# A change to a kernel

A Trainium2 kernel in Tile. Each change is traced through the code before it is run; then its result is given, and at the end why.

## The inputs

From the reference program:

~~~python
kernel_name = 'mk_xattn_ffn_d2_seqx_r8_b64c0d'
~~~

The reference program's inputs, by name, type and shape:

~~~text
x: float32 [16, 128, 256]
fside_S2_0: float32 [128]
ctx_2048: float32 [16, 128, 256]
L0_xattn_k: float32 [16, 256]
L0_ffn_W: float32 [256, 256]
L0_ffn_bias: float32 [256]
L0_ffn_rw1: float32 [64, 256]
L0_ffn_rb1: float32 [64]
L0_ffn_rw2: float32 [32, 64]
L0_ffn_rb2: float32 [32]
L0_ffn_A: float32 [16, 16, 256]
L0_ffn_B: float32 [16, 256, 16]
L0_ffn_gates: float32 [16]
L1_xattn_wq: float32 [256, 256]
L1_xattn_bq: float32 [256]
L1_xattn_wkv: float32 [512, 256]
L1_xattn_bkv: float32 [512]
L1_xattn_wp: float32 [256, 256]
L1_xattn_bp: float32 [256]
L1_ffn_router_w: float32 [32, 256]
L1_ffn_expert_bias: float32 [32]
L1_ffn_gate_w: float32 [32, 128, 256]
L1_ffn_up_w: float32 [32, 128, 256]
L1_ffn_down_w: float32 [32, 256, 128]
L1_ffn_shared_gate_w: float32 [128, 256]
L1_ffn_shared_up_w: float32 [128, 256]
L1_ffn_shared_down_w: float32 [256, 128]
~~~

## The kernel

This version passes the check below. Parts that the changes do not touch are left out, as marked.

~~~python
from contextlib import ExitStack
import concourse.bass as bass
import concourse.tile as tile
from concourse import mybir
from concourse.masks import make_identity
from concourse._compat import with_exitstack
F32 = mybir.dt.float32
U32 = mybir.dt.uint32
I32 = mybir.dt.int32
ET = mybir.EngineType
AF = mybir.ActivationFunctionType
ALU = mybir.AluOpType
AX = mybir.AxisListType
P = 128
B = 16
S = 128
# ... lines 17 to 19 left out
NF = S // NH
G = 4
NG = B // G
GT = G * S
# ... lines 24 to 26 left out
HW = 32
E1, TOPK, HID = 32, 4, 128
T = B * S
LATE = B - G
# ... lines 31 to 35 left out
ZB = 4
XW = D + 2
NO_ROW = 2 * T * TOPK
EPS = 1e-5
ROUND = 12582912.0
# ... lines 41 to 46 stand in the diff
        self.stages, self.engine, self.table = [], None, None
    def op(self, engine, ns):
        if self.t is None:
            return
        begin = self.t if engine == self.engine else self.t + self.HOP
        end = self.free_at[engine] = max(begin, self.free_at.get(engine, 0)) + ns
        if engine != "GP":
            self.t, self.engine = end, engine
# ... lines 55 to 59 left out
    def mark(self, *event, t=None):
        self.events[event] = self.t if t is None else t
    def take(self, tag, tile):
        if self.t is not None:
            done = self.banks[tag][1]
            self.open[id(tile)] = (done, len(done), tile)
            done.append(None)
    def done(self, tile):
        done, k, _ = self.open.pop(id(tile))
        done[k] = self.t
    def when(self, need):
        if isinstance(need, str):
            tag, _, n = need.partition("*")
            bufs, done = self.banks[tag]
            slots = [len(done) + i - bufs for i in range(int(n or 1))]
            times = [0 if k < 0 else done[k] if k < len(done) else None for k in slots]
            return None if None in times else max(times)
# ... lines 77 to 98 stand in the diff
            self.t = None
class Timed:
    def __init__(self, engine, key, order):
        self.engine, self.key, self.order = engine, key, order
    def __getattr__(self, name):
        call = getattr(self.engine, name)
        def told(*args, **kw):
            ins = call(*args, **kw)
            if self.order.t is not None:
                self.order.op(self.key, self.length(name, args, kw))
            return ins
        return told
    def length(self, name, args, kw):
# ... lines 112 to 121 left out
        if self.key == "PE":
# ... lines 123 to 127 left out
        if self.key == "A":
            scaled = any(not isinstance(kw.get(k, 0), (int, float)) for k in ("scale", "bias"))
            f = self.order.function(args[2].name) if name == "activation" else 0
            return f + 210 + 0.76 * n + (150 if scaled else 0)
        if self.key == "GP":
# ... lines 133 to 140 left out
def kernel_body(
# ... lines 142 to 156 left out
    wq,
# ... lines 158 to 161 left out
    wp,
# ... lines 163 to 167 left out
):
    nc = tc.nc
    order = Order()
    mark, done = order.mark, order.done
    V, A, PE, GP = [
        Timed(eng, key, order)
        for eng, key in ((nc.vector, "V"), (nc.scalar, "A"), (nc.tensor, "PE"), (nc.gpsimd, "GP"))
# ... lines 175 to 177 left out
    def open_psum(name, **banks):
# ... lines 179 to 182 left out
        order.banks = {tag: (bufs, []) for tag, bufs in banks.items()}
    def bank(tag, name):
        tile = psum["tiles"].tile([P, 512], F32, tag=tag, name=name, bufs=psum["banks"][tag])
        order.take(tag, tile)
# ... lines 187 to 190 left out
        return bank("b", name)
    def ps_c(name):
        return bank("c", name)
    open_psum("ps_conv", a=4, b=2, c=2)
# ... lines 195 to 201 stand in the diff
    ident = keep.tile([P, P], F32, name="ident")
    make_identity(nc, ident)
    flipped = keep.tile([P, P], F32, name="flipped")
    GP.memset(flipped, 0.0)
# ... lines 206 to 238 left out
    def layernorm_stats(src, n, pool, name, own=""):
        mv = pool.tile([P, n, 2], F32, tag=f"ln_mv{own}", bufs=1 if own != "" else 2, name=f"mv_{name}")
        for j in range(n):
            st = pool.tile([P, 6], F32, tag="ln_st", name=f"st_{name}_{j}", bufs=4)
            V.bn_stats(st, src[:, j, :])
            V.bn_aggr(mv[:, j, :], st)
# ... lines 245 to 250 left out
        for _ in range(3):
# ... lines 252 to 256 left out
    def normalize(dst, src, n, rs, nb):
        for j in range(n):
            A.activation(
                dst[:, j, :], src[:, j, :], AF.Identity, bias=nb[:, j : j + 1], scale=rs[:, j : j + 1]
            )
    def layernorm(dst, src, n, pool, name):
        rs, nb = layernorm_stats(src, n, pool, name)
        normalize(dst, src, n, rs, nb)
    def transpose_two(dst, src, j0, name, copy=None, bank=ps_b):
        pt = bank(f"pt_{name}_{j0}")
        ptv = pt.rearrange("p (j c s) -> p j c s", j=2, c=NC2)
        for j in range(2):
            for c in range(NC2):
                PE.transpose(ptv[:, j, c, :], src[:, j0 + j, c * P : (c + 1) * P], ident)
        (copy or evacuate)(dst[:, :, j0 : j0 + 2, :].rearrange("p c j s -> p j c s"), ptv)
    def transpose_pair(dst, src, name):
        for j0 in range(0, src.shape[1], 2):
            transpose_two(dst, src, j0, name)
    def quantize(dst, src, n, pool, name, own=""):
        am = pool.tile([P, n], F32, tag=f"q_am{own}", bufs=1 if own != "" else 2, name=f"am_{name}")
        V.tensor_reduce(am, src, AX.X, ALU.max, apply_absolute_value=True)
# ... lines 278 to 281 left out
        for j in range(n):
            V.tensor_scalar(dst[:, j, :], src[:, j, :], rs[:, j : j + 1], ROUND, ALU.mult, ALU.add)
        return sc
    def unquantize(dst, n, sc):
        for j in range(n):
            V.tensor_scalar(
                dst[:, j, :], dst[:, j, :], ROUND, sc[:, j : j + 1], ALU.subtract, ALU.mult
# ... lines 289 to 291 left out
    x1 = [keep.tile([P, G, D], F32, name=f"x1_{g}") for g in range(NG)]
    rows_i = keep.tile([P, B, TOPK], I32, name="rows_i")
    hit = keep.tile([P, B, E1], F32, name="hit")
    before = keep.tile([P, LATE + 1, E1], F32, name="before")
    V.memset(before[:, 0, :], 0.0)
    before_late = keep.tile([P, B - LATE + 1, E1], F32, name="before_late")
# ... lines 298 to 302 left out
    result_u = keep.tile([P, B, TOPK], U32, name="result_u")
    GP.iota(result_u, pattern=[[P * TOPK, B], [1, TOPK]], base=0, channel_multiplier=TOPK)
    mid_pool = tc.tile_pool(name="mid", bufs=1)
    mid = mid_pool.__enter__()
    kTs = [mid.tile([P, NC2, 2, GT], F32, name=f"kT_{i}") for i in range(2)]
    vas = [mid.tile([P, G, HEADS, HW], F32, name=f"va_{i}") for i in range(2)]
    cT = mid.tile([P, NC2, B, S], F32, name="cT")
# ... lines 310 to 312 left out
    with tc.tile_pool(name="conv", bufs=1) as cp:
        xs = []
        for g in range(NG):
            t = cp.tile([P, G, D], F32, name=f"xs_{g}")
            nc.sync.dma_start(t, x[g * G : (g + 1) * G].rearrange("b s d -> s b d"))
            xs.append(t)
        HB = B // 2
        for hf in range(2):
            cols = slice(hf * HB * S, (hf + 1) * HB * S)
            A.dma_start(cTf[:, :, cols], ctxT[:, cols].rearrange("(c p) t -> p c t", p=P))
        tt = cp.tile([P, NF, D], F32, name="tt")
        row = kpad.shape[1]
        for f in range(0, NF, 2):
            tr = cp.tile([P, 2, D], F32, tag="tr", name=f"tr_{f}", bufs=3)
            nc.sync.dma_start(tr, bass.AP(kpad.tensor, f * row, [[1, P], [row, 2], [1, D]]))
            pt = ps_c(f"ptt_{f}")
            PE.matmul(pt, flipped, tr.rearrange("p f l -> p (f l)"), start=True, stop=True)
            evacuate(tt[:, f : f + 2, :].rearrange("p f l -> p (f l)"), pt)
        skip_bc = cp.tile([P, S], F32, name="skip_bc")
        A.dma_start(skip_bc, skip.partition_broadcast(P))
        def load(src, shape, name, pool=mid, eng=None):
            t = pool.tile(shape, F32, name=name)
            (eng or nc.sync).dma_start(t, src)
# ... lines 336 to 349 left out
        bq_sb = load(bq, [P, NC2], "bq_sb")
# ... lines 351 to 357 left out
        kq = mid.tile([P, 2], F32, name="kq")
        V.tensor_scalar(kq[:, 1:2], odd, 0.25 / DH, None, ALU.mult)
        V.tensor_scalar(kq[:, 0:1], kq[:, 1:2], -1.0, 0.25, ALU.mult, ALU.add)
        bkq = mid.tile([P, NC2, 2], F32, name="bkq")
        for i in range(2):
            V.tensor_scalar(bkq[:, :, i], bk_sb, kq[:, i : i + 1], None, ALU.mult)
        zero = cp.tile([P, 2 * XW], F32, name="zero")
        GP.memset(zero, 0.0)
        for e in range(E1):
            rows = xs_dram[e * T : e * T + ZB * P]
            nc.sync.dma_start(
                rows.rearrange("(m p n) d -> p m (n d)", p=P, n=2),
# ... lines 370 to 372 left out
        vT = cp.tile([P, NC2, B, S], F32, name="vT")
        for g in range(NG):
# ... lines 375 to 377 left out
        oT = cp.tile([P, NC2, B, S], F32, name="oT")
        cube = [P, HB, NH, NH]
        for hf in range(2):
            bs = slice(hf * HB, (hf + 1) * HB)
            for f in range(NF):
                ch = slice(f * NH, (f + 1) * NH)
                kv = []
                for c in range(NC2):
                    t = cp.tile([P, 512], F32, tag=f"kv{c}", name=f"kv{c}_{hf}_{f}", bufs=3)
# ... lines 387 to 392 left out
                    kv.append(t)
                y = [ps_a(f"y{c}_{hf}_{f}") for c in range(NC2)]
# ... lines 395 to 397 left out
                for c in range(NC2):
                    pr = cp.tile([P, 512], F32, tag="pr", name=f"pr{c}_{hf}_{f}", bufs=3)
# ... lines 400 to 407 left out
            for c in range(NC2):
                flat = [P, HB, S]
                t1 = cp.tile(flat, F32, tag="sk1", name=f"sk1_{hf}_{c}", bufs=1)
                GP.tensor_tensor(t1, vT[:, c, bs, :], cT[:, c, bs, :], ALU.mult)
                GP.tensor_tensor(t1, t1, skip_bc.unsqueeze(1).to_broadcast(flat), ALU.mult)
                sk = cp.tile([P, HB * NF], F32, tag="sk", name=f"sk_{hf}_{c}", bufs=2)
# ... lines 414 to 416 left out
                t2 = cp.tile([P, HB * NF, NH], F32, tag="sk2", name=f"sk2_{hf}_{c}", bufs=1)
# ... lines 418 to 425 left out
            for b0 in range(hf * HB, (hf + 1) * HB, 2):
                po = ps_b(f"po_{b0}")
                pov = po.rearrange("p (j c l) -> p j c l", j=2, c=NC2)
                for j in range(2):
                    for c in range(NC2):
                        PE.transpose(pov[:, j, c, :], oT[:, c, b0 + j, :], ident)
                g, j0 = divmod(b0, G)
                V.tensor_tensor(
                    x1[g][:, j0 : j0 + 2, :],
                    xs[g][:, j0 : j0 + 2, :],
                    po.rearrange("p (j d) -> p j d", j=2),
# ... lines 437 to 440 left out
    def apart(ins, group, done):
        tc.declare_no_dep(ins, group=group, reason="disjoint rows")
        tc.add_to_no_dep_group(group, ins)
        done.append(ins)
    def after(ins, done):
        for d in done:
            tc.add_manual_dep(ins, d.name, sync_dep, reason="rows of all")
    at_pool = tc.tile_pool(name="at", bufs=2, reuse_waits="tile")
    gw = at_pool.__enter__()
    rt_pool = tc.tile_pool(name="rt", bufs=2, side="right", reuse_waits="tile")
    rt = rt_pool.__enter__()
# ... lines 452 to 458 left out
    acc = x1
    open_psum("ps_groups", s=3, b=2, v=1, c=2)
    def onehot(dst, idx, n, name):
        V.tensor_tensor(
            dst,
# ... lines 464 to 467 left out
    def top8(src, name, pool, own=""):
        n = src.shape[1]
        mx = pool.tile([P, n, 8], F32, tag=f"mx{own}", bufs=1 if own != "" else 2, name=f"mx_{name}")
        ix = pool.tile([P, n, 8], U32, tag=f"ix{own}", bufs=1 if own != "" else 2, name=f"ix_{name}")
        for j in range(n):
            V.max(mx[:, j, :], src[:, j, :])
            V.max_index(ix[:, j, :], mx[:, j, :], src[:, j, :])
        ixf = pool.tile([P, n, 8], F32, tag=f"ixf{own}", bufs=1 if own != "" else 2, name=f"ixf_{name}")
# ... lines 476 to 495 stand in the diff
            sc = quantize(wd, w, NC2, gw, nm, "w")
            unquantize(wd, NC2, sc)
            yield from turned(wdT[nm], wd, 0, nm)
            mark(nm)
# ... lines 500 to 529 stand in the diff
                bv_bc.rearrange("p (h d) -> p h d", d=DH),
                ALU.add,
            )
            done(pv)
        mark("k", t4)
    def prepare(g):
# ... lines 536 to 565 stand in the diff
        done(pl)
# ... lines 567 to 576 stand in the diff
        c2 = tile([P, G], "c2")
        V.tensor_tensor(c2, e2, c1, ALU.mult)
        co = tile(small, "co")
        oh = tile(small, "oh0")
        onehot(co, ixf[:, :, 0], E0, "co")
        V.tensor_tensor(co, co, c1.unsqueeze(2).to_broadcast(small), ALU.mult)
        onehot(oh, ixf[:, :, 1], E0, "oh")
        V.tensor_tensor(oh, oh, c2.unsqueeze(2).to_broadcast(small), ALU.mult)
# ... lines 585 to 591 stand in the diff
                    PE.matmul(
                        pas[j0][:, j * D : (j + 1) * D], xT[:, c, j0 + j, :], at_sb[:, c, :],
# ... lines 594 to 600 stand in the diff
                co[:, j0 : j0 + 2, :].unsqueeze(3).to_broadcast([P, 2, E0, R0]), ALU.mult,
# ... lines 602 to 608 stand in the diff
                for c in range(NC2):
# ... lines 610 to 616 stand in the diff
            )
            done(pf)
        def flat(j0):
            return wxs[j0].rearrange("p j e r -> p j (e r)")
# ... lines 621 to 623 left out
        wxTs[0] = tile([P, NC2, 2, S], "wxT")
        yield from turned(wxTs[0], flat(0), 0, f"w{g}_0")
        yield from weighted(2)
        yield from wide(0)
        wxTs[2] = tile([P, NC2, 2, S], "wxT")
        yield from turned(wxTs[2], flat(2), 0, f"w{g}_2")
# ... lines 630 to 647 stand in the diff
            for c in range(NC2):
                PE.matmul(
# ... lines 650 to 657 stand in the diff
        mark("prep", g)
    ready = {}
    QUARTERS = 4 * B
    ss, exs, pavs, ohs = {}, {}, {}, {}
    def scores():
# ... lines 663 to 669 stand in the diff
            for c in range(NC2):
                for i in range(2):
                    rows = slice((r + i) * HW, (r + i + 1) * HW)
                    PE.matmul(
                        ss[n + i][:, c * 2 * S : (c + 1) * 2 * S].rearrange("p (h m) -> p h m", h=2),
                        ready[g][rows, c, seq], kTs[g % 2][rows, c, :, seq],
                        start=True, stop=True, tile_position=((r + i) * HW, 0),
                    )
# ... lines 678 to 684 stand in the diff
            V.tensor_reduce(nm, scv, AX.X, ALU.max)
            exs[n] = gw.tile([P, 4, S], F32, tag="ex", name=f"ex_{n}", bufs=4)
            V.tensor_tensor(exs[n], scv, nm.unsqueeze(2).to_broadcast([P, 4, S]), ALU.subtract)
            done(sc)
            mark("shifted", n)
# ... lines 690 to 709 stand in the diff
            PE.matmul(
                pavs[b][a * HW : (a + 1) * HW, r * S : (r + 1) * S],
                vas[g % 2][:, j, a // 2 * NH + r * 2 + a % 2, :], eT[:, a, :], start=True, stop=True,
                tile_position=(0, a * HW),
# ... lines 714 to 734 stand in the diff
        ob = gw.tile([P, 1, D], F32, tag="ob", name=f"ob_{b}")
        V.tensor_tensor(
            ob.rearrange("p one (h d) -> p (one h) d", d=DH), pov[:, :, 0:DH],
            rd.unsqueeze(2).to_broadcast([P, HEADS, DH]), ALU.mult,
        )
# ... lines 740 to 758 stand in the diff
    xT4s = {}
    def scatter(row, b, k):
        d = GP.indirect_dma_start(
            out=xs_dram, in_=row, in_offset=None,
# ... lines 763 to 765 left out
        if b < LATE:
            early_scatters.append(d.ins)
        else:
            tc.add_to_no_dep_group("late", d.ins)
    def route(b0, n):
        g, j0 = divmod(b0, G)
# ... lines 772 to 780 stand in the diff
        else:
            xn = ra.tile([P, n, D], F32, tag="xnr", name=f"xnr_{b0}")
# ... lines 783 to 789 stand in the diff
        for j in range(0, n, 2):
# ... lines 791 to 797 stand in the diff
            for c in range(NC2):
                PE.matmul(
                    plv[:, j, :], xT4[:, c, j, :], rw_sb[:, c, :],
                    start=(c == 0), stop=(c == NC2 - 1),
                )
        shape = [P, n, E1]
# ... lines 804 to 820 stand in the diff
        V.tensor_scalar(um, u, 1.0, None, ALU.subtract)
        one = tmp("one")
        V.tensor_scalar(one, um, 0.0, None, ALU.is_equal)
# ... lines 824 to 841 stand in the diff
        four = [P, n, TOPK, E1]
        oh = rt.tile(four, F32, tag="oh4", name=f"oh4_{b0}", bufs=1)
        V.tensor_tensor(
            oh, iota_f.unsqueeze(1).unsqueeze(1).to_broadcast(four),
            ixf[:, :, :TOPK].unsqueeze(3).to_broadcast(four), ALU.is_equal,
        )
        tiles = slice(b0, b0 + n)
# ... lines 849 to 855 stand in the diff
        PE.matmul(prv, ones, sums[:, i0 : i0 + n, :].rearrange("p j e -> p (j e)"), start=False, stop=True)
        pick = rt.tile(four, F32, tag="pick", name=f"pick_{b0}", bufs=1)
        V.tensor_tensor(pick, oh, sco.unsqueeze(2).to_broadcast(four), ALU.mult)
        share = rt.tile([P, n, TOPK], F32, tag="share", name=f"share_{b0}")
        V.tensor_reduce(share, pick, AX.X, ALU.add)
        sm = rt.tile([P, n], F32, tag="sm", name=f"sm_{b0}")
# ... lines 862 to 868 left out
        V.tensor_tensor(
            row, prv.rearrange("p (j e) -> p j e", j=n),
            first.unsqueeze(1).to_broadcast(shape), ALU.add,
        )
        done(pr)
        V.tensor_tensor(pick, oh, row.unsqueeze(2).to_broadcast(four), ALU.mult)
        rows_f = rt.tile([P, n, TOPK], F32, tag="rows_f", name=f"rows_f_{b0}")
        V.tensor_reduce(rows_f, pick, AX.X, ALU.add)
        V.tensor_copy(rows_i[:, tiles, :], rows_f)
        for j in range(n):
            for k in range(TOPK):
                if last:
                    row = xe[:, j, k, :]
                else:
                    row = ra.tile([P, XW], F32, tag="xrow", name=f"xrow_{b0}_{j}_{k}", bufs=6)
                    GP.tensor_copy(row[:, :D], xn[:, j, :])
# ... lines 885 to 900 stand in the diff
        blocks_left(slice(0, E1))
# ... lines 902 to 930 stand in the diff
                    pd[:, j * D : (j + 1) * D],
# ... lines 932 to 938 stand in the diff
            )
            done(pd)
# ... lines 941 to 962 stand in the diff
        over = rt.tile([E1, RB - 1], F32, name="over", bufs=1)
        V.tensor_scalar(over, full[:E1, :], n, None, ALU.is_lt)
        more = rt.tile([E1, 1], F32, name="more", bufs=1)
# ... lines 966 to 975 stand in the diff
        past = rt.tile([P, E1], F32, name="past", bufs=1)
        V.tensor_scalar(past, cm[:, 0, :], part_f, None, ALU.is_le)
        er = rt.tile([P, 2], F32, name="er", bufs=1)
        V.tensor_reduce(er[:, 0:1], past, AX.X, ALU.add)
# ... lines 980 to 986 left out
        of = rt.tile([P, E1], F32, name="of", bufs=1)
        V.tensor_scalar(of, iota_f, er[:, 0:1], None, ALU.is_equal)
        V.tensor_tensor(of, of, rows_e, ALU.mult)
        rest = rt.tile([P, 1], F32, name="rest", bufs=1)
        V.tensor_reduce(rest, of, AX.X, ALU.add)
# ... lines 992 to 1009 stand in the diff
        blocks_left(slice(E1, NBLK))
    xs_blocks = xs_dram.rearrange("(n p) d -> n p d", p=P)
    def load_rows(b, rb):
        xb = yp.tile([P, XW], F32, tag="xb", name=f"xb_{b}", bufs=14)
        ld = nc.sync.dma_start(xb, xs_blocks[rb].rearrange("n p d -> (n p) d"))
        if b < E1:
            tc.declare_no_dep(ld.ins, group="late", reason="disjoint rows")
# ... lines 1017 to 1020 left out
    def turn(b, xb):
        pt = ps_b(f"xbt_{b}")
        for c in range(NC2):
            PE.transpose(pt[:, c * P : (c + 1) * P], xb[:, c * P : (c + 1) * P], ident)
        xbT = yp.tile([P, NC2, P], F32, tag="xbT", name=f"xbT_{b}", bufs=4)
        evacuate(xbT.rearrange("p c n -> p (c n)"), pt[:, :D])
        return xbT
    def hidden(b, xbT, w):
        pgu = ps_a(f"pgu_{b}")
        for c in range(NC2):
            PE.matmul(
                pgu[:, : 2 * P], xbT[:, c, :], w(c * 2 * HID, 2 * HID),
# ... lines 1033 to 1035 left out
        V.tensor_scalar(
            gu.rearrange("p w n -> p (w n)"), pgu[:, : 2 * P], 7.0, -7.0, ALU.min, ALU.max
        )
        A.activation(gu[:, 0, :], gu[:, 0, :], AF.Silu)
        hb = yp.tile([P, P], F32, tag="hb", name=f"hb_{b}", bufs=5)
        V.tensor_tensor(hb, gu[:, 0, :], gu[:, 1, :], ALU.mult)
        return hb
    def turn_hidden(b, hr):
        pt = ps_b(f"hbt_{b}")
        PE.transpose(pt[:, :P], hr, ident)
        hb = yp.tile([P, P], F32, tag="hbT", name=f"hbT_{b}", bufs=3)
        evacuate(hb, pt[:, :P])
        return hb
    def down(b, xb, hb, w):
        pd = ps_c(f"pdb_{b}")
        PE.matmul(pd[:, :D], hb, w(up0, D), start=True, stop=True)
        result(b, xb, pd)
    def result(b, xb, pd):
        yb = yp.tile([P, D], F32, tag="yb", name=f"yb_{b}", bufs=16)
        A.activation(yb, pd[:, :D], AF.Copy, scale=xb[:, D + 1 : D + 2])
# ... lines 1056 to 1066 left out
    def combine(pool):
        ygs = []
        for j in range(B):
# ... lines 1070 to 1074 left out
            ygs.append(yg)
        for j, yg in enumerate(ygs):
            dst = acc[j // G][:, j % G, :]
            E = {1: GP, 2: PE, 5: GP, 7: PE, 9: GP, 11: PE, 13: GP}.get(j, V)
            if E is PE:
                pt = ps_a(f"sum_{j}")
                for k in range(TOPK):
                    PE.matmul(pt[:, :D], ident, yg[:, k * D : (k + 1) * D], start=(k == 0), stop=False)
                PE.matmul(pt[:, :D], ident, dst, start=False, stop=True)
                A.copy(dst, pt[:, :D])
            else:
                E.tensor_tensor(yg[:, : 2 * D], yg[:, : 2 * D], yg[:, 2 * D :], ALU.add)
                E.tensor_tensor(yg[:, :D], yg[:, :D], yg[:, D : 2 * D], ALU.add)
                E.tensor_tensor(dst, dst, yg[:, :D], ALU.add)
            if j % 2:
                (nc.scalar if j % 4 == 1 else nc.sync).dma_start(
                    out[j - 1 : j + 1].rearrange("b s d -> s b d"),
                    acc[j // G][:, j % G - 1 : j % G + 1, :],
                )
    def chain(*stages):
# ... lines 1095 to 1116 stand in the diff
                PE.matmul(
                    pgu[:, i * P : (i + 1) * P], w((c * 2 + i) * HID, HID), xbT[:, c, :],
# ... lines 1119 to 1162 stand in the diff
    mid_pool.__exit__(None, None, None)
    wt_pool = tc.tile_pool(name="wt", bufs=1, reuse_waits="tile")
    wts = wt_pool.__enter__().tile([P, E1, moe_w.shape[2]], F32, name="wts")
    yp_pool = tc.tile_pool(name="yp", bufs=1, reuse_waits="tile")
# ... lines 1167 to 1175 left out
    def row_block(q):
        rb = nc.values_load(
            table[0:1, 1, q : q + 1], engines=[ET.SP], min_val=0, max_val=NRB - 1,
            skip_runtime_bounds_check_because="a block of the table",
# ... lines 1180 to 1186 stand in the diff
    open_psum("ps_blocks", a=4, b=2, c=2)
    LEAD, TURN, LAG = 8, 2, 3
    xbs, xbTs, hbs, ws = {}, {}, {}, {}
    def work_off(lo, hi):
        for i in range(lo - LEAD, hi + LAG):
# ... lines 1192 to 1195 left out
            if lo <= b < hi:
                xbTs[b] = turn(b, xbs[b])
# ... lines 1198 to 1204 left out
            if lo <= b < hi:
                down(b, xbs.pop(b), hbs.pop(b), ws.pop(b))
# ... lines 1207 to 1216 left out
def _inputs(i):
# ... lines 1218 to 1232 left out
    return {
        "x": a("x"),
        "ctxT": a("ctx_2048").transpose(2, 0, 1).reshape(D, B * S),
        "kpad": kpad,
        "skip": a("fside_S2_0").reshape(1, S),
# ... lines 1238 to 1246 left out
        "wq": a("L1_xattn_wq"),
# ... lines 1248 to 1251 left out
        "wp": a("L1_xattn_wp").reshape(D, NC2, 4, 2, DH).transpose(0, 2, 1, 3, 4).reshape(D, D),
# ... lines 1253 to 1257 left out
def kernel(**inputs):
# ... lines 1259 to 1265 left out
    for name, v in _inputs(inputs).items():
        v = _np.ascontiguousarray(v)
        arrays[f"in_{name}_dram"] = v
        args.append(
            nc.dram_tensor(f"in_{name}_dram", v.shape, _mybir.dt.from_np(v.dtype), kind="ExternalInput").ap()
        )
    args.append(nc.dram_tensor("out_0_dram", (B, S, D), F32, kind="ExternalOutput").ap())
# ... lines 1273 to 1276 left out
~~~

## The check

Each version is built for the chip and then run in the instruction-level simulator with its race detector on. The run must end, and the outputs must be finite and agree with the reference within bounds. A version can fail by a data race, a semaphore race, a deadlock, NaN or inf, wrong values, a read of memory that it has not written, or a refusal by the build. The simulator fills memory that was never written with NaN and refuses most reads of bytes that still belong to an earlier tile. Tile gives a tile its slot at its first write; tiles of one tag take their slots in the order in which the code first writes them, while other ready work may be reordered; a deadlock over slots is found when the kernel is built.

## Change 1, to the kernel above

~~~diff
--- before.py
+++ after.py
@@ -41,6 +41,7 @@
 RSQRT_BITS = float(0x5F3759DF)
 class Order:
     HOP = 150
+    NEAR = 143
     def __init__(self):
         self.t = None
         self.free_at, self.events, self.banks, self.open = {}, {}, {}, {}
@@ -77,22 +78,27 @@
         if isinstance(need[-1], int) and need[-1] < 0:
             return 0
         return self.events.get(need)
-    def add(self, stage, late=0):
-        self.stages.append([stage, 0, next(stage) or [], late])
+    def add(self, stage, due=0):
+        self.stages.append([stage, 0, next(stage), due])
     def run(self, *until):
         while self.stages and not (until and all(e in self.events for e in until)):
-            best = None
+            can = []
             for st in self.stages:
-                times = [self.when(n) for n in st[2]]
+                times = [self.when(n) for n in st[2][1:]]
                 if None not in times:
                     t = max([st[1], *times])
-                    if best is None or t + st[3] < best[0]:
-                        best = (t + st[3], t, st)
-            assert best, [st[2] for st in self.stages]
-            _, self.t, st = best
-            self.engine = None
+                    begin, engine = min(
+                        (max(t, self.free_at.get(e, 0)), e) for e in st[2][0].split("|")
+                    )
+                    can.append((begin, engine, st[3](begin) if callable(st[3]) else st[3], t, st))
+            assert can, [st[2] for st in self.stages]
+            begin, engine, *_ = min(can, key=lambda c: c[:3])
+            _, self.engine, _, self.t, st = min(
+                (c for c in can if c[1] == engine and c[0] <= begin + self.NEAR),
+                key=lambda c: (c[2], c[0]),
+            )
             try:
-                st[2] = next(st[0]) or []
+                st[2] = next(st[0])
                 st[1] = self.t + self.HOP
             except StopIteration:
                 self.stages.remove(st)
@@ -195,7 +201,7 @@
     flip = [0]
     def evacuate(dst, src):
         flip[0] ^= 1
-        if flip[0]:
+        if flip[0] if order.t is None else order.engine == "V":
             V.tensor_copy(dst, src)
         else:
             A.copy(dst, src)
@@ -476,20 +482,25 @@
         V.tensor_copy(ixf, ix)
         return mx, ixf
     def turned(dst, src, j0, name):
-        yield ["b"]
+        yield ["PE", "b"]
         pt = ps_b(f"pt_{name}_{j0}")
         ptv = pt.rearrange("p (j c s) -> p j c s", j=2, c=NC2)
         for j in range(2):
             for c in range(NC2):
                 PE.transpose(ptv[:, j, c, :], src[:, j0 + j, c * P : (c + 1) * P], ident)
-        yield
-        A.copy(dst[:, :, j0 : j0 + 2, :].rearrange("p c j s -> p j c s"), ptv)
+        yield ["A|V"]
+        evacuate(dst[:, :, j0 : j0 + 2, :].rearrange("p c j s -> p j c s"), ptv)
         done(pt)
+    def scaled(dst, src, scale, add):
+        if order.engine == "V":
+            V.tensor_scalar(dst, src, scale, add, ALU.mult, ALU.add)
+        else:
+            A.activation(dst, src, AF.Identity, bias=add, scale=scale)
     wdT = {nm: gw.tile([P, NC2, NC2, P], F32, name=f"{nm}_dT", bufs=1) for nm in ("wq", "wp")}
     wqdT, wpdT = [wdT[nm].rearrange("p c o s -> p c (o s)") for nm in ("wq", "wp")]
     def quantized_weights():
         for i, (nm, src) in enumerate((("wq", wq), ("wp", wp))):
-            yield
+            yield ["DMA"]
             w = rt.tile([P, NC2, D], F32, tag=f"gu{i}", name=f"{nm}_sb", bufs=1)
             nc.sync.dma_start(w, src.rearrange("(c p) o -> p c o", p=P))
             wd = rt.tile([P, NC2, D], F32, tag="pick", name=f"{nm}_d", bufs=1)
@@ -500,30 +511,26 @@
     def keys_values(t4):
         cols = slice(t4 * GT, (t4 + 1) * GT)
         for o in range(NC2):
-            yield ["c", ("pav", 16 * (t4 - 1) - 1)]
+            yield ["PE", "c", ("pav", 16 * (t4 - 1) - 1)]
             pk = ps_c(f"pk_{t4}_{o}")
             for c in range(NC2):
                 PE.matmul(
                     pk, wkv_sb[:, c, o * P : (o + 1) * P], cTf[:, c, cols],
                     start=(c == 0), stop=(c == NC2 - 1),
                 )
-            yield
-            V.tensor_scalar(
-                kTs[t4 % 2][:, o, 0, :], pk, kq[:, 0:1], bkq[:, o, 0:1], ALU.mult, ALU.add
-            )
-            A.activation(
-                kTs[t4 % 2][:, o, 1, :], pk, AF.Identity, bias=bkq[:, o, 1:2], scale=kq[:, 1:2]
-            )
+            for i in range(2):
+                yield ["A|V"]
+                scaled(kTs[t4 % 2][:, o, i, :], pk, kq[:, i : i + 1], bkq[:, o, i : i + 1])
             done(pk)
         for b in range(t4 * G, (t4 + 1) * G):
-            yield ["c"]
+            yield ["PE", "c"]
             pv = ps_c(f"pv_{b}")
             for c in range(NC2):
                 PE.matmul(
                     pv[:, :D], cT[:, c, b, :], wkv_sb[:, c, D : 2 * D],
                     start=(c == 0), stop=(c == NC2 - 1),
                 )
-            yield
+            yield ["V"]
             V.tensor_tensor(
                 vas[t4 % 2][:, b % G, :, 0:DH],
                 pv[:, :D].rearrange("p (h d) -> p h d", d=DH),
@@ -536,30 +543,30 @@
         own = g % 2
         def tile(shape, tag):
             return gw.tile(shape, F32, tag=f"{tag}{own}", name=f"{tag}_{g}", bufs=1)
-        yield [("prep", g - 2)]
+        yield ["V", ("prep", g - 2)]
         xn = tile([P, G, D], "xn")
         rs, nb = layernorm_stats(x1[g], G, gw, f"b{g}", own)
-        yield
+        yield ["A"]
         normalize(xn, x1[g], G, rs, nb)
         GP.tensor_tensor(x1[g], x1[g], bias0_bc.unsqueeze(1).to_broadcast([P, G, D]), ALU.add)
         xT = tile([P, NC2, G, S], "xT")
         for j0 in range(0, G, 2):
             yield from turned(xT, xn, j0, f"f{g}")
         xTf = xT.rearrange("p c j s -> p c (j s)")
-        yield ["c"]
+        yield ["PE", "c"]
         ph = ps_c(f"ph_{g}")
         for c in range(NC2):
             PE.matmul(ph[:RH, :], rw1_sb[:, c, :], xTf[:, c, :], start=(c == 0), stop=(c == NC2 - 1))
-        yield
+        yield ["A"]
         hT = tile([RH, GT], "hT")
         A.activation(hT, ph[:RH, :], AF.Silu, bias=rb1_sb)
         done(ph)
-        yield ["c"]
+        yield ["PE", "c"]
         pl = ps_c(f"pl_{g}")
         plv = pl[:, : G * E0].rearrange("p (j e) -> p j e", j=G)
         for j in range(G):
             PE.matmul(plv[:, j, :], hT[:, j * S : (j + 1) * S], rw2_sb, start=True, stop=True)
-        yield
+        yield ["V"]
         small = [P, G, E0]
         lg = tile(small, "lg0")
         V.tensor_tensor(lg, plv, rbg.unsqueeze(1).to_broadcast(small), ALU.add)
@@ -567,10 +574,10 @@
         mx, ixf = top8(lg, f"r{g}", gw, own)
         df = tile([P, G], "df")
         V.tensor_tensor(df, mx[:, :, 1], mx[:, :, 0], ALU.subtract)
-        yield
+        yield ["A"]
         e2 = tile([P, G], "e2")
         A.activation(e2, df, AF.Exp)
-        yield
+        yield ["V"]
         c1 = tile([P, G], "c1")
         V.tensor_scalar(c1, e2, 1.0, None, ALU.add)
         V.reciprocal(c1, c1)
@@ -585,7 +592,7 @@
         V.tensor_tensor(co, co, oh, ALU.add)
         pas, wxs, wxTs = {}, {}, {}
         def low(j0):
-            yield ["c"]
+            yield ["PE", "c"]
             pas[j0] = ps_c(f"pa_{g}_{j0}")
             for j in range(2):
                 for c in range(NC2):
@@ -594,7 +601,7 @@
                         start=(c == 0), stop=(c == NC2 - 1),
                     )
         def weighted(j0):
-            yield
+            yield ["V"]
             wxs[j0] = tile([P, 2, E0, R0], "wx")
             V.tensor_tensor(
                 wxs[j0], pas[j0].rearrange("p (j e r) -> p j e r", j=2, e=E0),
@@ -602,7 +609,7 @@
             )
             done(pas[j0])
         def wide(j0):
-            yield ["c"]
+            yield ["PE", "c"]
             pf = ps_c(f"pf_{g}_{j0}")
             for j in range(2):
                 o = pf[:, j * D : (j + 1) * D]
@@ -610,7 +617,7 @@
                     PE.matmul(o, xT[:, c, j0 + j, :], wt_sb[:, c, :], start=(c == 0), stop=False)
                 for c in range(NC2):
                     PE.matmul(o, wxTs[j0][:, c, j, :], bt_sb[:, c, :], start=False, stop=(c == NC2 - 1))
-            yield
+            yield ["V"]
             V.tensor_tensor(
                 x1[g][:, j0 : j0 + 2, :], x1[g][:, j0 : j0 + 2, :],
                 pf.rearrange("p (j d) -> p j d", j=2), ALU.add,
@@ -630,18 +637,18 @@
         yield from wide(2)
         xn = tile([P, G, D], "xn")
         rs, nb = layernorm_stats(x1[g], G, gw, f"c{g}", own)
-        yield
+        yield ["A"]
         normalize(xn, x1[g], G, rs, nb)
         GP.tensor_tensor(x1[g], x1[g], bp_bc.unsqueeze(1).to_broadcast([P, G, D]), ALU.add)
-        yield
+        yield ["V"]
         sc = quantize(xn, xn, G, gw, f"x{g}", own)
-        yield
+        yield ["V"]
         unquantize(xn, G, sc)
         xT = tile([P, NC2, G, S], "xT")
         for j0 in range(0, G, 2):
             yield from turned(xT, xn, j0, f"q{g}")
         for o in range(NC2):
-            yield ["c", ("wq",), ("S", 8 * (g - 2) - 1)]
+            yield ["PE", "c", ("wq",), ("S", 8 * (g - 2) - 1)]
             if o == 0:
                 qT = gw.tile([P, NC2, GT], F32, tag="qT", name=f"qT_{g}", bufs=3)
             pq = ps_c(f"pq_{g}_{o}")
@@ -650,8 +657,11 @@
                     pq, wqdT[:, c, o * P : (o + 1) * P], xT[:, c].rearrange("p j s -> p (j s)"),
                     start=(c == 0), stop=(c == NC2 - 1),
                 )
-            yield
-            A.activation(qT[:, o, :], pq, AF.Identity, bias=bq_sb[:, o : o + 1])
+            yield ["A|V"]
+            if order.engine == "V":
+                V.tensor_scalar(qT[:, o, :], pq, bq_sb[:, o : o + 1], None, ALU.add)
+            else:
+                A.activation(qT[:, o, :], pq, AF.Identity, bias=bq_sb[:, o : o + 1])
             done(pq)
         ready[g] = qT
         mark("q", g)
@@ -663,7 +673,7 @@
         for n in range(0, QUARTERS, 2):
             b, r = divmod(n, 4)
             g, j = divmod(b, G)
-            yield [("q", g), ("k", g), "s*2"]
+            yield ["PE", ("q", g), ("k", g), "s*2"]
             seq = slice(j * S, (j + 1) * S)
             for i in range(2):
                 ss[n + i] = bank("s", f"s_{n + i}")
@@ -678,7 +688,7 @@
             mark("S", n // 2)
     def shifted():
         for n in range(QUARTERS):
-            yield [("S", n // 2), ("turn", n - 4)]
+            yield ["V", ("S", n // 2), ("turn", n - 4)]
             sc = ss.pop(n)
             scv = sc.rearrange("p (a m) -> p a m", a=4)
             nm = gw.tile([P, 4], F32, tag="nm", name=f"nm_{n}", bufs=4)
@@ -690,20 +700,20 @@
     def quarter(n):
         b, r = divmod(n, 4)
         g, j = divmod(b, G)
-        yield [("shifted", n), ("exp", n - 1)]
+        yield ["A", ("shifted", n), ("exp", n - 1)]
         ex = exs.pop(n)
         A.activation(ex, ex, AF.Exp)
         mark("exp", n)
-        yield ["b", ("turn", n - 1)]
+        yield ["PE", "b", ("turn", n - 1)]
         pt = ps_b(f"pe_{n}")
         for a in range(4):
             PE.transpose(pt[:, a * S : (a + 1) * S], ex[:, a, :], ident)
         mark("turn", n)
-        yield [("pav", n - 3)]
+        yield ["A|V", ("pav", n - 3)]
         eT = gw.tile([P, 4, S], F32, tag="eT", name=f"eT_{n}", bufs=3)
-        A.copy(eT.rearrange("p a n -> p (a n)"), pt)
+        evacuate(eT.rearrange("p a n -> p (a n)"), pt)
         done(pt)
-        yield [("pav", n - 1), *(["v"] if r == 0 else [])]
+        yield ["PE", ("pav", n - 1), *(["v"] if r == 0 else [])]
         if r == 0:
             pavs[b] = bank("v", f"pav_{b}")
         for a in range(4):
@@ -714,21 +724,21 @@
             )
         mark("pav", n)
         if r == 3:
-            yield [("po", b - 1)]
+            yield ["A|V", ("po", b - 1)]
             ohs[b] = gw.tile([P, 4, S], F32, tag="oh", name=f"oh_{b}", bufs=1)
             pav = pavs.pop(b)
-            A.copy(ohs[b].rearrange("p r n -> p (r n)"), pav)
+            evacuate(ohs[b].rearrange("p r n -> p (r n)"), pav)
             done(pav)
             mark("oh", b)
     def projected(b):
         g, j = divmod(b, G)
-        yield ["c", ("oh", b), ("po", b - 1), ("acc", b - 2)]
+        yield ["PE", "c", ("oh", b), ("po", b - 1), ("acc", b - 2)]
         oh = ohs.pop(b)
         po = ps_c(f"po_{b}")
         for r in range(4):
             PE.transpose(po[:, r * S : (r + 1) * S], oh[:, r, :], ident)
         mark("po", b)
-        yield
+        yield ["V"]
         pov = po.rearrange("p (h d) -> p h d", d=HW)
         rd = gw.tile([P, HEADS], F32, tag="rd", name=f"rd_{b}")
         V.reciprocal(rd, pov[:, :, DH])
@@ -740,19 +750,19 @@
         done(po)
         od = gw.tile([P, 1, D], F32, tag="od", name=f"od_{b}")
         sc = quantize(od, ob, 1, gw, f"o{b}")
-        yield ["b"]
+        yield ["PE", "b"]
         pt = ps_b(f"pot_{b}")
         for c in range(NC2):
             PE.transpose(pt[:, c * P : (c + 1) * P], od[:, 0, c * P : (c + 1) * P], ident)
-        yield
+        yield ["A"]
         oTb = gw.tile([P, NC2, S], F32, tag="oTb", name=f"oTb_{b}")
         A.activation(oTb.rearrange("p c n -> p (c n)"), pt[:, :D], AF.Identity, bias=minus_round)
         done(pt)
-        yield ["c", ("wp",)]
+        yield ["PE", "c", ("wp",)]
         pp = ps_c(f"pp_{b}")
         for c in range(NC2):
             PE.matmul(pp[:, :D], oTb[:, c, :], wpdT[:, c, :], start=(c == 0), stop=(c == NC2 - 1))
-        yield
+        yield ["V"]
         V.scalar_tensor_tensor(acc[g][:, j, :], pp[:, :D], sc, acc[g][:, j, :], ALU.mult, ALU.add)
         done(pp)
         mark("acc", b)
@@ -772,9 +782,9 @@
         src = acc[g][:, j0 : j0 + n, :]
         last = b0 >= LATE
         sums, i0, first = (before_late, b0 - LATE, row_late) if last else (before, b0, row0)
-        yield [("acc", b) for b in range(b0, b0 + n)]
+        yield ["V", ("routed", b0), *[("acc", b) for b in range(b0, b0 + n)]]
         rs, nb = layernorm_stats(src, n, rt, f"d{b0}")
-        yield
+        yield ["A"]
         if last:
             xe = rt.tile([P, n, TOPK, XW], F32, tag="xe", name=f"xe_{b0}", bufs=1)
             xn, ends = xe[:, :, 0, :D], xe[:, :, :, D:]
@@ -783,7 +793,7 @@
             ends = ra.tile([P, n, TOPK, 2], F32, tag="ends", name=f"ends_{b0}")
         normalize(xn, src, n, rs, nb)
         GP.tensor_copy(ends[:, :, :, 0].bitcast(U32), result_u[:, b0 : b0 + n, :])
-        yield [("shared", g - 2)]
+        yield ["DMA", ("shared", g - 2)]
         if j0 == 0:
             xT4s[g] = rt.tile([P, NC2, G, S], F32, tag="xT4", name=f"xT4_{g}")
         xT4 = xT4s[g][:, :, j0 : j0 + n, :]
@@ -791,7 +801,7 @@
             yield from turned(xT4, xn, j, f"m{b0}")
         if j0 + n == G:
             mark("xT4", g)
-        yield ["c"]
+        yield ["PE", "c"]
         pl = ps_c(f"pr_{b0}")
         plv = pl[:, : n * E1].rearrange("p (j e) -> p j e", j=n)
         for j in range(n):
@@ -804,17 +814,17 @@
         def tmp(name):
             return rt.tile(shape, F32, tag=name, name=f"{name}_{b0}", bufs=1)
         z = tmp("z")
-        yield
+        yield ["V"]
         V.tensor_copy(z, plv)
         done(pl)
-        yield
+        yield ["A"]
         e = tmp("e")
         A.activation(e, z, AF.Abs)
         A.activation(e, e, AF.Exp, scale=-1.0)
         if last:
             for j in range(n):
                 A.copy(xe[:, j, 1:, :D], xe[:, j, 0:1, :D].to_broadcast([P, TOPK - 1, D]))
-        yield
+        yield ["V"]
         u = tmp("u")
         V.tensor_scalar(u, e, 1.0, None, ALU.add)
         um = rt.tile(shape, F32, tag="row", name=f"um_{b0}", bufs=1)
@@ -824,18 +834,18 @@
         V.tensor_tensor(um, um, one, ALU.add)
         V.reciprocal(um, um)
         V.tensor_tensor(um, um, e, ALU.mult)
-        yield
+        yield ["A"]
         ln = tmp("ln")
         A.activation(ln, u, AF.Ln)
-        yield
+        yield ["V"]
         V.tensor_tensor(ln, ln, um, ALU.mult)
         V.tensor_tensor(one, one, e, ALU.mult)
         V.tensor_tensor(ln, ln, one, ALU.add)
         V.scalar_tensor_tensor(z, z, 0.0, ln, ALU.max, ALU.add)
         sco = tmp("sco")
-        yield
+        yield ["A"]
         A.activation(sco, z, AF.Sqrt)
-        yield
+        yield ["V"]
         bsc = tmp("bsc")
         V.tensor_tensor(bsc, sco, eb_bc.unsqueeze(1).to_broadcast(shape), ALU.add)
         _, ixf = top8(bsc, f"m{b0}", rt)
@@ -849,7 +859,7 @@
         V.tensor_reduce(hit[:, tiles, :], oh.rearrange("p j k e -> p j e k"), AX.X, ALU.add)
         for j in range(n):
             V.tensor_tensor(sums[:, i0 + j + 1, :], sums[:, i0 + j, :], hit[:, b0 + j, :], ALU.add)
-        yield ["c"]
+        yield ["PE", "c"]
         pr = ps_c(f"prank_{b0}")
         prv = pr[:, : n * E1]
         PE.matmul(prv, tri, hit[:, tiles, :].rearrange("p j e -> p (j e)"), start=True, stop=False)
@@ -885,16 +895,17 @@
                     GP.tensor_copy(row[:, D:], ends[:, j, k, :])
                 scatter(row, b0 + j, k)
         mark("rows", b0, t=order.free_at["GP"] + 2500)
+        mark("routed", b0 + n)
     def blocks_left(cols):
         free = rt.tile([P, NBLK], F32, tag="free", name=f"free_{cols.start}", bufs=1)[:, cols]
         V.tensor_scalar(free, left[:, cols], part_f, None, ALU.is_le)
         V.tensor_scalar(none[:, cols], free, float(NO_ROW), None, ALU.mult)
         V.tensor_scalar(bits[:, cols], free, 1.0, None, ALU.subtract)
     def first_counts():
-        yield ["c"]
+        yield ["PE", "c", ("routed", LATE)]
         pn = ps_c("pn_early")
         PE.matmul(pn[:, :E1], ones, before[:, LATE, :], start=True, stop=True)
-        yield
+        yield ["V"]
         V.tensor_copy(left[:, :E1], pn[:, :E1])
         V.scalar_tensor_tensor(row_late, pn[:, :E1], float(P), row0, ALU.max, ALU.add)
         done(pn)
@@ -902,29 +913,29 @@
         mark("first")
     up0 = NC2 * 2 * HID
     def shared_expert(g):
-        yield [("xT4", g)]
+        yield ["DMA", ("xT4", g)]
         xT4 = xT4s.pop(g)
         wgu = wsh[:, :up0].rearrange("p (c w i) -> p c w i", c=NC2, w=2)
         xTf = xT4.rearrange("p c j s -> p c (j s)")
         gu = []
         for w in range(2):
-            yield ["c"]
+            yield ["PE", "c", ("shared", g - 1)]
             pgu = ps_c(f"pg{w}_{g}")
             for c in range(NC2):
                 PE.matmul(pgu, wgu[:, c, w, :], xTf[:, c, :], start=(c == 0), stop=(c == NC2 - 1))
-            yield
+            yield ["V"]
             t = rt.tile([P, GT], F32, tag=f"gu{w}", name=f"gus{w}_{g}", bufs=1)
             V.tensor_scalar(t, pgu, 7.0, -7.0, ALU.min, ALU.max)
             done(pgu)
             gu.append(t)
         mark("shared", g)
         gc, uc = gu
-        yield
+        yield ["A"]
         A.activation(gc, gc, AF.Silu)
-        yield
+        yield ["V"]
         V.tensor_tensor(uc, gc, uc, ALU.mult)
         for j0 in range(0, G, 2):
-            yield ["c"]
+            yield ["PE", "c"]
             pd = ps_c(f"pd_{g}_{j0}")
             for j in range(2):
                 PE.matmul(
@@ -932,7 +943,7 @@
                     uc[:, (j0 + j) * S : (j0 + j + 1) * S], wsh[:, up0 : up0 + D],
                     start=True, stop=True,
                 )
-            yield
+            yield ["V"]
             V.tensor_tensor(
                 acc[g][:, j0 : j0 + 2, :], acc[g][:, j0 : j0 + 2, :],
                 pd.rearrange("p (j d) -> p j d", j=2), ALU.add,
@@ -941,22 +952,22 @@
     count = keep.tile([1, 1], I32, name="count")
     table = keep.tile([1, 2, P], I32, name="table")
     def block_table():
-        yield ["c"]
+        yield ["PE", "c", ("routed", B)]
         pn = ps_c("pn")
         PE.matmul(pn[:E1, 0:1], before[:, LATE, :], ones[:, 0:1], start=True, stop=True)
         PE.matmul(pn[:E1, 1:2], before_late[:, B - LATE, :], ones[:, 0:1], start=True, stop=True)
         n_two = rt.tile([E1, 2], F32, name="n_two", bufs=1)
         n = rt.tile([E1, 1], F32, name="n_e", bufs=1)
-        yield
+        yield ["V"]
         V.tensor_copy(n_two, pn[:E1, 0:2])
         done(pn)
         V.scalar_tensor_tensor(n, n_two[:, 0:1], float(P), n_two[:, 1:2], ALU.max, ALU.add)
         own = rt.tile([E1, E1], F32, name="own", bufs=1)
         V.tensor_scalar(own, ident[:E1, :E1], n, None, ALU.mult)
-        yield ["c"]
+        yield ["PE", "c"]
         pw = ps_c("pw")
         PE.matmul(pw[:, :E1], ones[:E1, :], own, start=True, stop=True)
-        yield
+        yield ["V"]
         rows_e = rt.tile([P, E1], F32, name="rows_e", bufs=1)
         V.tensor_copy(rows_e, pw[:, :E1])
         done(pw)
@@ -966,10 +977,10 @@
         V.tensor_reduce(more, over, AX.X, ALU.add)
         more_bc = rt.tile([E1, P], F32, name="more_bc", bufs=1)
         V.tensor_copy(more_bc, more.to_broadcast([E1, P]))
-        yield ["c"]
+        yield ["PE", "c"]
         pc = ps_c("pc")
         PE.matmul(pc[:, : 2 * E1], more_bc, upto.rearrange("p a e -> p (a e)"), start=True, stop=True)
-        yield
+        yield ["V"]
         cm = rt.tile([P, 2, E1], F32, name="cm", bufs=1)
         V.tensor_copy(cm.rearrange("p a e -> p (a e)"), pc[:, : 2 * E1])
         done(pc)
@@ -992,18 +1003,18 @@
         V.scalar_tensor_tensor(rest, off, -float(P), rest, ALU.mult, ALU.add)
         more_own = rt.tile([NDYN, NDYN], F32, name="more_own", bufs=1)
         V.tensor_scalar(more_own, ident[:NDYN, :NDYN], rest[:NDYN, :], None, ALU.mult)
-        yield ["c"]
+        yield ["PE", "c"]
         pw = ps_c("pleft")
         PE.matmul(pw[:, :NDYN], ones[:NDYN, :], more_own, start=True, stop=True)
-        yield
+        yield ["V"]
         V.tensor_copy(left[:, E1:NBLK], pw[:, :NDYN])
         done(pw)
         V.tensor_scalar(er[:, 0:1], er[:, 0:1], float(E1 - 1), None, ALU.min)
-        yield ["c"]
+        yield ["PE", "c"]
         pe = ps_c("per")
         for i in range(2):
             PE.matmul(pe[0:1, i * P : (i + 1) * P], er[:, i : i + 1], ident, start=True, stop=True)
-        yield
+        yield ["V"]
         V.tensor_copy(table.rearrange("p a q -> p (a q)"), pe[0:1, : 2 * P])
         V.tensor_copy(count, cm[0:1, 0, E1 - 1 : E1])
         done(pe)
@@ -1095,22 +1106,22 @@
         for stage in stages:
             yield from stage
     def expert(b):
-        yield [("rows", LATE - 2), ("first",), ("xbt", b - 10), ("down", b - 14)]
+        yield ["DMA", ("rows", LATE - 2), ("first",), ("xbt", b - 10), ("down", b - 14)]
         nc.sync.dma_start(wts[:, b, :], moe_w[b])
         xb = load_rows(b, slice(b * RB, b * RB + 1))
         order.op("DMA", 1300)
         mark("in", b, t=order.free_at["DMA"] + 2500)
         w = own_weights(b)
-        yield ["b", ("in", b), ("xbt", b - 1)]
+        yield ["PE", "b", ("in", b), ("xbt", b - 1)]
         pt = ps_b(f"xbt_{b}")
         for c in range(NC2):
             PE.transpose(pt[:, c * P : (c + 1) * P], xb[:, c * P : (c + 1) * P], ident)
         mark("xbt", b)
-        yield [("pgu", b - 4)]
+        yield ["A|V", ("pgu", b - 4)]
         xbT = yp.tile([P, NC2, P], F32, tag="xbT", name=f"xbT_{b}", bufs=4)
         evacuate(xbT.rearrange("p c n -> p (c n)"), pt[:, :D])
         done(pt)
-        yield ["s", ("pgu", b - 1)]
+        yield ["PE", "s", ("pgu", b - 1)]
         pgu = bank("s", f"pgu_{b}")
         for i in range(2):
             for c in range(NC2):
@@ -1119,44 +1130,44 @@
                     start=(c == 0), stop=(c == NC2 - 1),
                 )
         mark("pgu", b)
-        yield [("hb", b - 3)]
+        yield ["V", ("hb", b - 3)]
         gu = yp.tile([P, 2, P], F32, tag="gu", name=f"gu_{b}", bufs=3)
         V.tensor_scalar(
             gu.rearrange("p w n -> p (w n)"), pgu[:, : 2 * P], 7.0, -7.0, ALU.min, ALU.max
         )
         done(pgu)
-        yield
+        yield ["A"]
         A.activation(gu[:, 0, :], gu[:, 0, :], AF.Silu)
-        yield [("down", b - 5)]
+        yield ["V", ("down", b - 5)]
         hb = yp.tile([P, P], F32, tag="hb", name=f"hb_{b}", bufs=5)
         V.tensor_tensor(hb, gu[:, 0, :], gu[:, 1, :], ALU.mult)
         mark("hb", b)
-        yield ["v", ("down", b - 1)]
+        yield ["PE", "v", ("down", b - 1)]
         pd = bank("v", f"pdb_{b}")
         PE.matmul(pd[:, :D], hb, w(up0, D), start=True, stop=True)
-        yield
+        yield ["A"]
         result(b, xb, pd)
         done(pd)
         mark("down", b)
     in_order = tc.manual_schedule(engines={ET.PE, ET.DVE, ET.Activation})
     in_order.__enter__()
     for g in range(NG):
-        order.add(prepare(g))
-    order.add(chain(*[keys_values(g) for g in range(NG)]))
-    order.add(quantized_weights())
-    order.add(scores())
-    order.add(shifted())
+        order.add(prepare(g), 20 * g - 24+ (0.9 if g == 1 else 0))
+        order.add(keys_values(g), 20 * g - (-2))
+    order.add(quantized_weights(), (-17))
+    order.add(scores(), 1)
+    order.add(shifted(), 1)
     for n in range(QUARTERS):
-        order.add(quarter(n))
+        order.add(quarter(n), n)
     for b in range(B):
-        order.add(projected(b))
-    order.add(
-        chain(
-            *[route(g * G, G) for g in range(NG - 2)], route(LATE - G, 2), route(LATE - 2, 2),
-            first_counts(), route(LATE, 2), route(LATE + 2, 2), block_table(),
-        )
-    )
-    order.add(chain(*[shared_expert(g) for g in range(NG)]), 1000)
+        order.add(projected(b), 4 * b + 4.5)
+    mark("routed", 0, t=0)
+    for b, n in ((0, 4), (4, 4), (8, 2), (10, 2), (12, 2), (14, 2)):
+        order.add(route(b, n), 4 * (b + n) + ((-12) if b < 8 else (-2)))
+    order.add(first_counts(), 4 * LATE + (-2))
+    order.add(block_table(), 4 * B + 1.5)
+    for g in range(NG):
+        order.add(shared_expert(g), QUARTERS + 16+ (-1)*g)
     order.run(("acc", B - 1), ("first",))
     ra_pool.__exit__(None, None, None)
     at_pool.__exit__(None, None, None)
@@ -1180,7 +1191,7 @@
         )
         return bass.ds(rb, 1)
     for b in range(E1):
-        order.add(expert(b), 1000)
+        order.add(expert(b), QUARTERS + (-10) + 0.73*b)
     order.run()
     in_order.__exit__(None, None, None)
     rt_pool.__exit__(None, None, None)
~~~

### Trace

1. Hunks in order.
   - `Order` gains `NEAR`. `add` takes `due`, and `run` picks an engine per stage, then the lowest due within 143 ns.
   - `evacuate` follows `order.engine` while a stage runs.
   - `turned`, the K writes, `qT`, `eT`, `oh` and `xbT` may go to ScalarE or VectorE, through `scaled` for K.
   - Every printed yield starts with an engine name.
   - `keys_values`, `route` and `shared_expert` leave their chains. New events are `("routed", b)`, and the shared matmuls wait for `("shared", g - 1)`.
   - Touched tags include banks `b|c|s|v`, `kTs`, `vas`, `qT`, `eT`, `oh`, `gu0`, `gu1`, `xT4`, `xe`, `xbT`. No shape changes.

2. The picker. `for n in st[2][1:]` needs a list from every yield. Each yield in the diff has one: `["DMA"]`, `["A|V"]`, `["PE", "c", ...]`. A bare yield would give `None[1:]`, and none is printed. `min(can, key=lambda c: c[:3])` compares a number, a string and a number, so generators are never compared. The second `min` filters on `c[1] == engine and c[0] <= begin + self.NEAR`, and the first choice always satisfies that. Closed.

3. Engine choice. `self.engine` is set before `next(st[0])`. In an `A|V` stage the branch is read before any op changes it, since each `scaled` has its own yield. `self.t` is the ready time, and `op` takes the max with `free_at`. Outside `run`, `order.t is None` restores the flip. Closed.

4. Operands. `V.tensor_scalar(dst, src, scale, add, ALU.mult, ALU.add)` reads one PSUM tensor and two fp32 `[P, 1]` pointers. The old code had the same form for index 0. ScalarE now may take `bias=bkq[:, o, 0:1]`, `scale=kq[:, 0:1]`, and it allows per-partition pointers. `qT` on VectorE adds `bq_sb`, one PSUM input. The Trainium skill's PSUM page allows one PSUM tensor input on VectorE and any read by ScalarE. Destinations are fp32 SBUF. Both formulas give the same value. Closed.

5. Can ScalarE and VectorE read bank `pk` at once? The two K writes may land on different engines, which that page names a collision. All instructions go through Tile, which serializes two engines on one bank within a tensor. `done(pk)` comes after both stages. Closed.

6. K and V without the chain: can `keys_values(2)` overwrite `kTs[0]` early? Its gate is `("pav", 16 * (t4 - 1) - 1)`: t4=0 and 1 give negative, free; t4=2 gives pav 15, the last quarter of batch 3; t4=3 gives pav 31. `pav` n waits for n-1, so all reads of group t4-2 are already issued. `vas` is written after those gates. `qT` has 3 buffers; g=3 waits S 7, the last score pair of group 0. Closed.

7. Attention slots.
   - `eT` has 3 buffers, gate pav n-3.
   - `ex` has 4, gate turn n-4.
   - `oh` has 1, gate po b-1.
   - `projected` waits acc b-2, matching two-buffer `od` and `oTb`.

   Moving the copy to VectorE adds no live tile. Banks are taken only when `when` finds the slot's last holder done: with c=2 and k tiles taken, entry k-2 must have a time. Closed.

8. Routes. `mark("routed", 0, t=0)` gives 0, which is not None. The list yields 4, 8, 10, 12, 14, 16, each the next `b0`. So two routes never interleave, and the one-buffer tags `z`, `pick`, `oh4`, `xe` keep sequential use. `first_counts` waits for 12 = LATE, `block_table` for 16 = B.

9. `row_late`: may route(12) read it before `first_counts` writes it? Both wait for routed 12 and nothing orders the write before the read. Route(12) reads it as `first` only after statistics, normalize, transposes, logits, the Abs/Exp, Ln and Sqrt stages, top8 and the rank matmul. `first_counts` is one PE stage and one V stage, with due 46 against 54. Its only other need is a `c` bank, and later projections have due at least 48.5. The write comes first in program order by a wide margin, and Tile then orders the read. Closed by the due values, not by a gate.

10. `pick` and `gu0/gu1` are also used by `quantized_weights`. Route needs acc, acc needs `("wp",)`, and that is marked after `turned`. The last weight transposes are issued first. Closed.

11. `shared_expert` is out of its chain. `gu{w}` has bufs=1. Could `gus0_{g}` be written before `gus0_{g-1}` is last read? `mark("shared", g)` stands before `A.activation(gc, gc, AF.Silu)`, before the product and before the two down stages. The gate `("shared", g - 1)` therefore does not cover those reads. The dues are 80, 79, 78, 77, so a later group wins a tie. If the clamp of g precedes the product of g-1 on in-order VectorE, it waits for a release that stands behind it: a slot deadlock at build.

12. Does that interleaving arise? Group g also needs `("xT4", g)`, marked inside the route of its last batches: 3, 7, 11, 15. Adjacent groups are four batches of attention apart, 16 quarters. After its mark, group g-1 needs one Silu, one product and two matmul pairs. The picker first takes the earliest begin, so a low-priority stage runs wherever its engine has a gap over 143 ns. Attention stages depend on each other across engines (turn n-4, pav n-3), which makes gaps likely. Saturated V or A would starve it. The hidden timing figures decide this; the printed lines show a margin of many stages, not a gate.

13. `xT4` has two buffers; route g waits `("shared", g - 2)`, which follows the shared expert's gate and up matmuls reading it, and `("routed", b0)`, which follows the logits matmuls reading it. `shared_expert` adds into `acc[g]` only after xT4, when the route has normalized every row. Closed.

14. Pool exits. The first run ends at acc 15 and `first`. `ra` serves routes before LATE, all done by routed 12. `gw` users other than projected(14)'s all feed acc 15; projected(14) is one batch ahead with a lower due. Closed, for projected(14) by its due and spacing, not by a gate.

15. Experts. Their gates are unchanged: xbt b-10, down b-14, pgu b-4 for four `xbT`, hb b-3 for three `gu`, down b-5 for five `hb`. The due rises by 0.73 per b, so equal starts go in order. The activation in `result` stays on ScalarE. Closed.

16. Weighing. Values, operands, banks and K/V reuse close by quoted gates. The riskiest access is the VectorE write of `gus0_{g}` into the single `gu0` slot. It is held off only by `("xT4", g)` arriving four batches later, and a failure there would be a deadlock at build. Next is `row_late`, held by its due. The spacing makes a pass the likelier forecast.

Verdict before the run: it passes the check (chance of passing: 73 in 100).

### Result

The version deadlocked.

~~~text
DeadlockException: Deadlock detected!
Tile gus0_1_3399 (needed by I-3400, InstTensorScalarPtr from kernel.py::112) is waiting for a slot of tag 'gu0' of pool 'rt' (bufs=1); all of that tag's slots are held by gus0_0_3290.
Tile pg1_1_3441 (needed by I-3442, InstMatmult from kernel.py::112) is waiting for a slot of tag 'c' of pool 'ps_groups' (bufs=2); all of that tag's slots are held by pg0_1_3376, po_8_3411.
If the tiles on a line above must be live at the same time, raise bufs= for their tag or give some of them another tag.
  line 1284, in kernel: with _tile.TileContext(nc) as tc:
~~~

## Trying a fix

Step 11 found it: the clamp into gus0_1 waits for the single gu0 slot of gus0_0, and pg1_1 queues behind pg0_1. The gate needs an event after the last down matmul, which also covers gu1. Step 9's lost row_late order gets its gate back.

~~~diff
--- before.py
+++ after.py
@@ -783,5 +783,6 @@
         last = b0 >= LATE
         sums, i0, first = (before_late, b0 - LATE, row_late) if last else (before, b0, row0)
-        yield ["V", ("routed", b0), *[("acc", b) for b in range(b0, b0 + n)]]
+        needs = [("first",)] if last else []
+        yield ["V", ("routed", b0), *needs, *[("acc", b) for b in range(b0, b0 + n)]]
         rs, nb = layernorm_stats(src, n, rt, f"d{b0}")
         yield ["A"]
@@ -920,5 +921,5 @@
         gu = []
         for w in range(2):
-            yield ["PE", "c", ("shared", g - 1)]
+            yield ["PE", "c", ("summed", g - 1)]
             pgu = ps_c(f"pg{w}_{g}")
             for c in range(NC2):
@@ -950,4 +951,5 @@
             )
             done(pd)
+        mark("summed", g)
     count = keep.tile([1, 1], I32, name="count")
     table = keep.tile([1, 2, P], I32, name="table")
~~~

Group g now takes its first bank only after group g-1 has issued its Silu, product and all down matmuls, so every release of gu0 and gu1 stands earlier in program order. No cycle arises: summed needs nothing of a later group, and first needs only routed 12. No space is added. The remaining risk is a second fault in the changed interleaving, such as another tag whose order rested on the old chain in left-out lines. Chance of passing: 86 in 100.

The patched version passed the check.

The run confirms that the two gates together build and pass; the patched version was not run on a chip. The `summed` gate cures the fault. It gives up overlap between one group's tail and the next group's first matmuls: among the shared experts it restores the order that the old chain gave, while their separate due values stay. The `("first",)` gate adds order that no run showed to be needed. The forecast's "first needs only routed 12" is false: `first_counts` also needs a `c` bank.

## Why change 1 failed

The rule that decides the case is in the kernel's own code: `manual_schedule` keeps each engine that it lists in written order, so no read that the release of a one-buffer tile needs may stand, on a listed engine, behind the write that reuses the slot or behind anything that waits for that write. Here the clamp into `gus0_1` and the product that reads `gus0_0` are both on VectorE. Before the change, `chain(*[shared_expert(g) for g in range(NG)])` gave that order by ending one group before the next began. `mark("shared", g)` had only to free `xT4`, whose last reads come before it; it was never placed to free `gu0` or `gu1`.

On a chip. The build stops while the instructions are being ordered, so no program exists and nothing reaches a chip.

The trace in hindsight. Step 11 found the fault exactly and left it open. Step 12 then dismissed it: "the printed lines show a margin of many stages, not a gate". It assumed that group 0's remaining stages would run in the four batches before group 1's `xT4`. Against that stood printed lines: shared stages carry due 80 and 79, while attention quarters carry their own n, at most 63, so group 0's tail loses to them on any one engine whenever both can begin within 143 ns of the earliest. Once both groups are ready, 79 beats 80, so the later group can overtake. Step 12 was right that the exact times need unprinted figures, but a missing gate with a reversed priority should have outweighed a guessed margin. Step 16 ranked this access first and still forecast a pass.

Step 9's `row_late` order was held by no gate, only by its due and by the stages of route(12) that come before the read. A due decides only between stages of one engine that can begin within 143 ns of the earliest, so "Closed by the due values" claims too much. No run failed on it, and the patched version gates it. Step 6's "already issued" is sound.

To carry over. When a change splits a chain of stages into separately picked ones under a manual schedule, check for each one-buffer tag what keeps the reads of the tile before from standing behind the write that reuses its slot, or behind anything that waits for that write. An event marked after the last of those reads is the simple way to be sure; expected spacing is no substitute, least of all when the priorities favour the later user.
